# A change to a kernel

A Trainium2 kernel in Tile. Each change is traced through the code before it is run; then its result is given, and at the end why.

## The inputs

From the reference program:

~~~python
kernel_name = 'mk_prb_d1_jaxref_r8_d2275f'
_drawn_inputs = setup_inputs
def setup_inputs(seed: int=0):
    np.random.seed(seed)
    _w = jnp.asarray
    def _L0_attn_setup():
        import jax, jax.numpy as jnp
        import numpy as np
        B, S, E, H = (2, 256, 128, 8)
        DH = E // H
        F = DH // 2
        key = jax.random.key(seed)
        ks = jax.random.split(key, 7)
        sc = E ** (-0.5)
        return {'x': jax.random.normal(ks[0], (B, S, E), dtype=jnp.float32), 'Wq': jax.random.normal(ks[1], (E, E), dtype=jnp.float32) * sc, 'Wk': jax.random.normal(ks[2], (E, E), dtype=jnp.float32) * sc, 'Wv': jax.random.normal(ks[3], (E, E), dtype=jnp.float32) * sc, 'norm_w': jnp.ones((H, DH), dtype=jnp.float32), 'Wo': jax.random.normal(ks[4], (E, E), dtype=jnp.float32) * sc, 'bo': jnp.zeros((E,), dtype=jnp.float32), 'diff_weight': jnp.float32(0.2)}
    _L0_attn_in = _L0_attn_setup()
    def _L0_ffn_setup():
        import jax, jax.numpy as jnp
        import numpy as np
        D_MODEL, FF_DIM = (128, 256)
        N_SHARED, N_ROUTED, TOP_K = (1, 8, 2)
        BATCH, SEQ = (2, 256)
        key = jax.random.key(seed)
        ks = jax.random.split(key, 8)
        init = lambda k, shape: jax.random.normal(k, shape, jnp.float32) * 0.02
        x = jax.random.normal(ks[0], (BATCH, SEQ, D_MODEL), jnp.float32)
        Wg = init(ks[1], (D_MODEL, N_ROUTED))
        Ws1 = init(ks[2], (D_MODEL, FF_DIM))
        Ws3 = init(ks[3], (D_MODEL, FF_DIM))
        Ws2 = init(ks[4], (FF_DIM, D_MODEL))
        We1 = init(ks[5], (N_ROUTED, D_MODEL, FF_DIM))
        We3 = init(ks[6], (N_ROUTED, D_MODEL, FF_DIM))
        We2 = init(ks[7], (N_ROUTED, FF_DIM, D_MODEL))
        return {'x': x, 'Wg': Wg, 'Ws1': Ws1, 'Ws3': Ws3, 'Ws2': Ws2, 'We1': We1, 'We3': We3, 'We2': We2}
    _L0_ffn_in = _L0_ffn_setup()
    _d = {'L0_attn_x': _L0_attn_in['x'], 'L0_attn_Wq': _L0_attn_in['Wq'], 'L0_attn_Wk': _L0_attn_in['Wk'], 'L0_attn_Wv': _L0_attn_in['Wv'], 'L0_attn_norm_w': _L0_attn_in['norm_w'], 'L0_attn_Wo': _L0_attn_in['Wo'], 'L0_attn_bo': _L0_attn_in['bo'], 'L0_attn_diff_weight': _L0_attn_in['diff_weight'], 'L0_ffn_Wg': _L0_ffn_in['Wg'], 'L0_ffn_Ws1': _L0_ffn_in['Ws1'], 'L0_ffn_Ws3': _L0_ffn_in['Ws3'], 'L0_ffn_Ws2': _L0_ffn_in['Ws2'], 'L0_ffn_We1': _L0_ffn_in['We1'], 'L0_ffn_We3': _L0_ffn_in['We3'], 'L0_ffn_We2': _L0_ffn_in['We2']}
    _x0 = _d['L0_attn_x']
    _d['L0_attn_x'] = jax.random.normal(jax.random.fold_in(jax.random.key(seed), 1), (8, 512, 128), dtype=_x0.dtype)
    del _x0
    return _d
def setup_inputs(seed=0):
    import zlib
    import numpy as np
    out = dict(_drawn_inputs(seed))
    spreads = {'L0_attn_norm_w': (1.0, 0.2), 'L0_attn_bo': (0.0, 0.1)}
    factors = {'L0_ffn_Wg': 8.0,
     'L0_ffn_Ws1': 8.0,
     'L0_ffn_Ws3': 8.0,
     'L0_ffn_Ws2': 8.0,
     'L0_ffn_We1': 8.0,
     'L0_ffn_We3': 8.0,
     'L0_ffn_We2': 8.0}
    for name, (base, spread) in spreads.items():
        noise = np.random.default_rng([zlib.crc32(name.encode()), seed]).standard_normal(out[name].shape)
        drawn = base * np.exp(spread * noise) if base else spread * noise
        out[name] = jnp.asarray(drawn.astype(out[name].dtype))
    for name, factor in factors.items():
        out[name] = (out[name] * factor).astype(out[name].dtype)
    return out
~~~

## The kernel

This version passes the check below. Parts that the changes do not touch are left out, as marked.

~~~python
import math
from collections import deque
from contextlib import ExitStack
import concourse.bass as bass
import concourse.tile as tile
from concourse import mybir
from concourse.ap import dram_disjoint_views
from concourse.masks import make_identity, make_upper_triangular
from concourse._compat import with_exitstack
F32 = mybir.dt.float32
F32R = mybir.dt.float32r
I32 = mybir.dt.int32
AF = mybir.ActivationFunctionType
ALU = mybir.AluOpType
AX = mybir.AxisListType
PSUM = bass.MemoryType.PSUM
P = 128
H, DH, F = 8, 16, 8
LN_EPS = 1e-05
RMS_EPS = 1.1920928955078125e-07
TOP_K, N_SHARED = 2, 1
HH = 2 * H
STACK = 4 * F
SHIFT = STACK
WHOLE = 64
# ... lines 26 to 45 left out
):
    nc = tc.nc
    B, S, E = x.shape
    NT = S // P
    NE, _, FF = We1.shape
    NF = FF // P
    OUT_SCALE = 0.5 / (N_SHARED + TOP_K)
    TILES = B * NT
    BLOCKS = TOP_K * TILES + NE
    QUAD = 4
    QUADS = BLOCKS // QUAD
    assert BLOCKS % QUAD == 0
    const = ctx.enter_context(tc.tile_pool(name="const", bufs=1))
    p1 = ctx.enter_context(tc.tile_pool(name="p1", bufs=1))
    p2 = ctx.enter_context(tc.tile_pool(name="p2", bufs=2))
    p3 = ctx.enter_context(tc.tile_pool(name="p3", bufs=3))
    p4 = ctx.enter_context(tc.tile_pool(name="p4", bufs=4))
    p12 = ctx.enter_context(tc.tile_pool(name="p12", bufs=12))
    p9 = ctx.enter_context(tc.tile_pool(name="p9", bufs=9))
    ps_1 = ctx.enter_context(tc.tile_pool(name="ps_1", bufs=1, space=PSUM))
    ps_3 = ctx.enter_context(tc.tile_pool(name="ps_3", bufs=3, space=PSUM))
    dram = ctx.enter_context(tc.tile_pool(name="dram", bufs=1, space=bass.MemoryType.DRAM))
    def small_psum(name):
        return ps_3.tile([P, S], F32, tag="mm", name=name)
    SENT = E + 4
    def load_x(b, name, queue=nc.sync):
        xt = p9.tile([P, NT, SENT], F32, tag="x", name=f"{name}_{b}")
        queue.dma_start(out=xt[:, :, :E], in_=x[b].rearrange("(p t) e -> p t e", t=NT))
        return xt
    sent = {0: load_x(0, "xn")}
    WIDE = 2 * FF + NF * E
    def early(name, *widths):
        t = p12.tile([P, WIDE], F32, tag="w", name=name)
        begin = [sum(widths[:i]) for i in range(len(widths) + 1)]
        return [t[:, i:j] for i, j in zip(begin, begin[1:])]
# ... lines 81 to 84 left out
    for i, w in enumerate((Wq, Wk, Wv, Wo)):
        (nc.scalar if i < 2 else nc.sync).dma_start(out=w_raw[:, i, :], in_=w)
    for b in range(1, B):
        sent[b] = load_x(b, "xn", nc.scalar if b < 3 else nc.sync)
    xn = {b: t[:, :, :E] for b, t in sent.items()}
    minus_half = const.tile([P, NT], F32, name="minus_half")
    nc.gpsimd.memset(minus_half, -0.5)
    ident = const.tile([P, P], F32, name="ident")
# ... lines 93 to 97 left out
    wg = const.tile([P, NE], F32, name="wg")
    nc.sync.dma_start(out=wg, in_=Wg)
    LONG = H * S
    noughts = dram.tile([2, LONG], F32, name="noughts")
    dw = const.tile([P, 1], F32, name="dw")
    nw = const.tile([P, 1], F32, name="nw")
    bo_b = const.tile([P, E], F32, name="bo_b")
    s1 = const.tile([P, FF], F32, name="s1")
    s3 = const.tile([P, FF], F32, name="s3")
    s2 = const.tile([P, NF, E], F32, name="s2")
    def later_loads():
        nc.sync.dma_start(
            out=noughts.rearrange("a (p e) -> (a p) e", e=2 * LONG // P), in_=zeros[:, : 2 * LONG // P]
        )
        nc.sync.dma_start(out=dw, in_=diff_weight.partition_broadcast(P))
        nc.sync.dma_start(out=nw, in_=norm_w.rearrange("h (e o) -> (h e) o", o=1))
        nc.sync.dma_start(out=bo_b, in_=bo.partition_broadcast(P))
        nc.sync.dma_start(out=s1, in_=Ws1)
        nc.sync.dma_start(out=s3, in_=Ws3)
        nc.sync.dma_start(out=s2, in_=Ws2.rearrange("(c p) d -> p c d", p=P))
        nc.sync.dma_start(out=results[TOP_K * T + BLOCKS * P :, :], in_=zeros[0:1, :])
    experts = dram.tile([NE * P, WIDE], F32, name="experts")
    T = B * S
    slots = dram.tile([BLOCKS * P, SENT], F32, name="slots")
    results = dram.tile([TOP_K * T + BLOCKS * P + 1, E], F32, name="results")
    rev = const.tile([P, NE], F32, name="rev")
# ... lines 124 to 126 left out
    for i in range(2):
        vals.append(const.tile([P, NT, H, 32], F32, name=f"vals{i}"))
        qst.append(const.tile([P, H, S], F32R, name=f"qst{i}"))
        kst.append(const.tile([P, H, S], F32R, name=f"kst{i}"))
# ... lines 131 to 139 left out
    def later_constants():
        nc.gpsimd.memset(qst[1].bitcast(F32), 0.0)
        nc.gpsimd.memset(kst[1].bitcast(F32), 1.0)
        nc.gpsimd.memset(ones, 1.0)
        for e in range(NE):
            nc.gpsimd.memset(rev[:, e : e + 1], float(NE - e))
    state = {b: {} for b in range(B)}
    def norm(b):
        xt = xn[b]
        stats = p2.tile([P, NT, 6], F32, tag="stats", name=f"stats_{b}")
        both = p2.tile([P, NT, 2], F32, tag="both", name=f"both_{b}")
# ... lines 151 to 154 left out
        rstd = p2.tile([P, NT], F32, tag="rstd", name=f"rstd_{b}")
        nc.vector.tensor_scalar(rstd, both[:, :, 1], LN_EPS, None, ALU.add)
        nc.gpsimd.tensor_tensor(rstd, rstd, minus_half, ALU.pow)
        yield
        for t in range(NT):
            (nc.gpsimd if b else nc.vector).tensor_scalar(
                xt[:, t, :], xt[:, t, :], both[:, t, 0:1], rstd[:, t : t + 1], ALU.subtract, ALU.mult
            )
        yield
    def empty(q):
        fill = fills[q % 2]
        at = numbers_of["slot"][:, q * QUAD : (q + 1) * QUAD]
        nc.gpsimd.tensor_scalar(fill[:, :, E], at, float(TOP_K * T), None, ALU.add)
        nc.gpsimd.tensor_copy(fill[:, :, E + 1], at)
        nc.sync.dma_start(
            out=slots[q * QUAD * P : (q + 1) * QUAD * P, :].rearrange("(n p) e -> p n e", p=P), in_=fill
        )
        emptied.append(q)
    def turn(b):
        px = small_psum(f"px_{b}")
        for t in range(NT):
            nc.tensor.transpose(px[:, t * P : (t + 1) * P], xn[b][:, t, :], ident)
        xnT = p3.tile([P, S], F32, tag="xnT", name=f"xnT_{b}")
        return xnT, px
    gated = []
    pgs = []
    def gates(b, xnT):
        if not pgs:
            pgs.append(small_psum("pg"))
        for t in range(NT):
            i = b * NT + t
            nc.tensor.matmul(
                pgs[0][:, i * NE : (i + 1) * NE], xnT[:, t * P : (t + 1) * P], wg, start=True, stop=True
            )
    def norm_later(b):
        yield 0, 0
        yield "late"
        run(norm(b))
    def gates_later(rows):
        previous = None
        for b, ready_at in rows.items():
            while step < ready_at:
                yield 0, 0
            yield 1.35, 1
            if previous:
                gates(*previous)
            if b in state and "xnT" in state[b]:
                previous = b, state[b]["xnT"]
                continue
            xnT, px = turn(b)
            previous = b, xnT
            yield "late"
            nc.scalar.copy(xnT, px)
        yield 0.9, 0
        gates(*previous)
        yield "late"
        nc.scalar.activation(
            gate.rearrange("p t e -> p (t e)"), pgs[0][:, : TILES * NE], AF.Exp, scale=-1.0
        )
        held.pop()
        gated.append(True)
    share = const.tile([P, TOP_K, TILES], F32, name="share")
    expert_of = const.tile([P, BLOCKS], I32, name="expert_of")
    results_at = const.tile([P, BLOCKS], mybir.dt.uint32, name="results_at")
    def route():
        numbers = numbers_of["step"]
        wide = [P, TILES, NE]
        def temp(name, shape=wide):
            return const.tile(shape, F32, name=name)
        place = const.tile([P, TOP_K, TILES], mybir.dt.uint32, name="place")
        pauses = 0
        def pause():
            nonlocal pauses
            if pauses % 2 == 0:
                yield 0, 0
            yield ("soon", "late")[pauses % 2]
            pauses += 1
        yield from pause()
        nc.vector.tensor_scalar(gate, gate, 1.0, None, ALU.add)
        for half in range(2):
            yield from pause()
            some = gate[:, half * TILES // 2 : (half + 1) * TILES // 2, :]
            nc.vector.reciprocal(some, some)
        at, counts = early("at_counts", *[TILES * NE] * 2)
        at = at.rearrange("p (t e) -> p t e", e=NE)
        counts = counts.rearrange("p (e t) -> p e t", e=NE)
        (picked,) = early("picked", TOP_K * TILES * NE)
        picked = picked.rearrange("p (k t e) -> p k t e", k=TOP_K, e=NE)
        first = temp("first", [P, TILES])
        left = gate
        for k in range(TOP_K):
# ... lines 246 to 253 left out
            yield from pause()
            nc.vector.tensor_reduce(first, at, AX.X, ALU.max)
            nc.vector.tensor_tensor(
                picked[:, k], at, first.unsqueeze(2).to_broadcast(wide), ALU.is_equal
            )
        nc.gpsimd.tensor_tensor(at, picked[:, 0], picked[:, 1], ALU.add)
# ... lines 260 to 262 left out
        n = TILES * NE
        nc.tensor.matmul(pc[:, :n], before, flat, start=True, stop=True)
        nc.tensor.matmul(pc[:, n : 2 * n], ones[:, :P], flat, start=True, stop=True)
        yield "soon"
        total = temp("total", [P, TILES])
        nc.vector.tensor_tensor(total, share[:, 0, :], share[:, 1, :], ALU.add)
        nc.vector.reciprocal(total, total)
        for k in range(TOP_K):
            nc.vector.scalar_tensor_tensor(
                share[:, k, :], share[:, k, :], OUT_SCALE, total, ALU.mult, ALU.mult
            )
        yield "late"
        pauses = 0
        nc.vector.tensor_copy(
            counts, pc[:, n : 2 * n].rearrange("p (t e) -> p e t", e=NE)
        )
        ends = p2.tile([P, NE, TILES], F32, tag="h", name="ends")
# ... lines 280 to 294 left out
        steps = temp("steps", [P, TILES])
        nc.vector.tensor_scalar(steps, numbers[:, :TILES], float(P), None, ALU.mult)
        full = rest.rearrange("p t e -> p (t e)").rearrange("p (e t) -> p e t", e=NE)
        nc.vector.tensor_tensor(
# ... lines 299 to 309 left out
        past = p2.tile([P, BLOCKS, NE - 1], F32, tag="th", name="past")
# ... lines 311 to 318 left out
        nc.vector.tensor_copy(expert_of, owner)
        owned.append(True)
        yield "late"
        nc.vector.tensor_tensor(behind, behind, used, ALU.subtract)
        nc.vector.scalar_tensor_tensor(behind, behind, float(P), begin, ALU.mult, ALU.subtract)
# ... lines 324 to 333 left out
        slot = temp("slot_of", [P, TOP_K, TILES])
        for k in range(TOP_K):
            yield from pause()
            nc.vector.tensor_tensor(picked[:, k], picked[:, k], at, ALU.mult)
            nc.vector.tensor_reduce(slot[:, k, :], picked[:, k], AX.X, ALU.add)
            nc.vector.tensor_scalar(place[:, k, :], slot[:, k, :], 0.0, None, ALU.max)
        views = dram_disjoint_views(slots[:, :], TOP_K * TILES)
        def send(b, k, t):
            if k == t == 0:
                of_row = slice(b * NT, (b + 1) * NT)
                nc.gpsimd.tensor_scalar(sent[b][:, :, E], numbers_of["token"], float(b * S), None, ALU.add)
                nc.gpsimd.tensor_copy(sent[b][:, :, E + 1], slot[:, 0, of_row])
                nc.gpsimd.tensor_copy(sent[b][:, :, E + 2], share[:, 0, of_row])
# ... lines 347 to 350 left out
            nc.gpsimd.indirect_dma_start(
                out=views[TOP_K * i + k],
                out_offset=bass.IndirectOffsetOnAxis(ap=place[:, k, i : i + 1], axis=0),
                in_=sent[b][:, t, :],
                in_offset=None,
            )
            if (k, t) == (TOP_K - 1, NT - 1):
                rows_sent.append(b)
            if len(rows_sent) == B:
                routed.append(True)
                loads.extend(waiting)
        while len(emptied) < QUADS:
            yield 0, 0
        for b in range(B):
            for k in range(TOP_K):
                for t in range(NT):
                    errands.append(lambda b=b, k=k, t=t: send(b, k, t))
    blocks, done = {}, set()
    errands = deque()
# ... lines 370 to 373 left out
    mark = const.tile([1, 2], F32, name="mark")
    results_of = []
    owned, routed, fetched = [], [], []
    waiting = []
# ... lines 378 to 383 left out
    held = []
    combined = []
    def keep_expert(e):
        rows = slice(e * P, (e + 1) * P)
        nc.sync.dma_start(out=experts[rows, 0:FF], in_=We1[e])
        nc.sync.dma_start(out=experts[rows, FF : 2 * FF], in_=We3[e])
        nc.sync.dma_start(
            out=experts[rows, 2 * FF :].rearrange("p (c d) -> p c d", c=NF),
            in_=We2[e].rearrange("(c p) d -> p c d", p=P),
        )
    def in_blocks(out, rows, half):
        for i in range(2 * half, 2 * half + 2):
            some = slice(32 * i, 32 * i + 32)
            nc.sync.dma_start(
                out=out[some, :].rearrange("r (n e) -> r n e", e=32),
                in_=rows[:, some].rearrange("(n r) e -> r n e", r=32),
            )
    def fetch(q):
        xq = p3.tile([P, QUAD, SENT], F32, tag="xq", name=f"xq_{q}").rearrange("p n e -> p (n e)")
# ... lines 403 to 405 left out
        def take(half):
            in_blocks(xq[:, :S], these, half)
            if half:
                nc.sync.dma_start(
                    out=blocks[q][1], in_=these[:, E:].rearrange("(n p) e -> p n e", p=P)
                )
                landing.append(turns + 5)
        def load(n):
            w = p12.tile([P, WIDE], F32, tag="w", name=f"w_{q}_{n}")
# ... lines 415 to 424 left out
            if n == QUAD - 1:
                fetched.append(q)
                for half in range(2):
                    (loads if routed else waiting).append(lambda half=half: take(half))
        yield 0, 0
        yield "late"
        for n in range(0, QUAD, 2):
            loads.append(lambda n=n: (load(n), load(n + 1)))
    def swiglu(products, tag, name):
        yield 1.75, 2
        ph, pl = products()
        yield "soon"
        th = p2.tile([P, S], F32, tag="th", name=f"th_{name}")
        nc.scalar.activation(th, ph, AF.Tanh, scale=0.5)
        nc.vector.scalar_tensor_tensor(th, th, 1.0, ph, ALU.add, ALU.mult)
        yield "late"
        h = p2.tile([P, S], F32, tag=tag, name=f"h_{name}")
        nc.vector.tensor_tensor(h, th, pl, ALU.mult)
        return h
    def expert(q):
        yield 0, 0
        yield "late"
        tokens, sent_with, ws = blocks.pop(q)
        xT = p2.tile([P, S], F32, tag="xT", name=f"xT_{q}")
        nc.vector.transpose(xT, tokens)
        these = slice(q * QUAD, (q + 1) * QUAD)
        second = p2.tile([P, QUAD], F32, tag="rms", name=f"second_{q}")
        nc.vector.tensor_tensor(second, sent_with[:, :, 1], numbers_of["slot"][:, these], ALU.not_equal)
# ... lines 453 to 455 left out
        part = p4.tile([P, QUAD], F32, tag="part", name=f"part_{q}")
        nc.vector.tensor_tensor(part, second, sent_with[:, :, 3], ALU.mult)
        nc.vector.tensor_tensor(part, part, sent_with[:, :, 2], ALU.add)
        hs = []
        for c in range(NF):
            def products():
                pair = []
                for i in range(2):
                    ph = small_psum(f"ph_{q}_{c}_{i}")
                    for n in range(QUAD):
                        ns = slice(n * P, (n + 1) * P)
                        f = i * FF + c * P
                        nc.tensor.matmul(
                            ph[:, ns], ws[n][:, f : f + P], xT[:, ns], start=True, stop=True
                        )
                    pair.append(ph)
                return pair
            hs.append((yield from swiglu(products, "h", f"{q}_{c}")))
        yield 1.8, 1
        py = small_psum(f"py_{q}")
        for n in range(QUAD):
            ns = slice(n * P, (n + 1) * P)
            for c in range(NF):
# ... lines 479 to 481 left out
                )
        yield "late"
        y = p2.tile([P, QUAD, E], F32, tag="y", name=f"y_{q}")
        nc.scalar.copy(y.rearrange("p n e -> p (n e)"), py)
        if not results_of:
            results_of.extend(dram_disjoint_views(results[:, :], BLOCKS))
        def scatter(n):
            if n == 0:
                nc.gpsimd.tensor_tensor(
                    y, y, part.unsqueeze(2).to_broadcast([P, QUAD, E]), ALU.mult
                )
            j = q * QUAD + n
            nc.gpsimd.indirect_dma_start(
                out=results_of[j],
                out_offset=bass.IndirectOffsetOnAxis(ap=results_at[:, j : j + 1], axis=0),
                in_=y[:, n, :],
                in_offset=None,
            )
            if n == QUAD - 1:
                stored.add(q)
        for n in range(QUAD):
            errands.append(lambda n=n: scatter(n))
        done.add(q)
    def settle(b):
        st = state[b]
        st["sums"] = st.get("sums", 0) + 1
        if st["sums"] == 3:
            nc.sync.dma_start(out=out[b].rearrange("(p t) e -> p t e", t=NT), in_=st["r"])
            del state[b]
    def residual(b):
        st = state[b]
        yield 0, 0
        yield "late"
        def load():
            st["r"] = load_x(b, "r")[:, :, :E]
            if b >= AHEAD:
                st["s"] = p3.tile([P, QUAD, SENT], F32, tag="xq", name=f"s_{b}")[:, :, :E]
                nc.sync.dma_start(out=st["s"], in_=shared_sums[b].rearrange("(p t) e -> p t e", t=NT))
        loads.appendleft(load)
        while "r" not in st:
            yield 0, 0
        yield 0, 0
        yield "late"
        r = st["r"]
        nc.gpsimd.tensor_tensor(r, r, bo_b.unsqueeze(1).to_broadcast([P, NT, E]), ALU.add)
# ... lines 527 to 529 left out
    def combine(b):
# ... lines 531 to 534 left out
        for k in range(TOP_K):
            at = k * T + b * S
            pool, tag = ((p2, "y"), (p3, "xq"))[k]
            y = pool.tile([P, NT, (E, SENT)[k]], F32, tag=tag, name=f"ym_{b}_{k}")[:, :, :E]
# ... lines 539 to 544 left out
        for k, y in enumerate(ys):
            yield ("soon", "late")[k]
            (nc.vector, nc.gpsimd)[k].tensor_tensor(r, r, y, ALU.add)
        settle(b)
    def prepare(b):
        st = state[b]
        if "xnT" not in st:
            yield 0.45, 1
            st["xnT"], px = turn(b)
            yield "late"
            nc.scalar.copy(st["xnT"], px)
        xnT = st["xnT"]
        yield 1.75, 2
        pqs = [small_psum(f"pq_{b}_{i}") for i in range(2)]
        for i in range(2):
            nc.tensor.matmul(
                pqs[i],
                w_c[:, i].rearrange("p i f u -> p (i f u)") if b else w_rest[:, i],
                xnT,
                start=True,
                stop=True,
            )
        parts = []
        for i in range(2):
            yield ("soon", "late")[i]
            upper = p1.tile([P, S], F32R, tag=f"upper{i}", name=f"upper_{b}_{i}")
            nc.scalar.copy(upper, pqs[i])
            lower = p1.tile([P, S], F32R, tag=f"lower{i}", name=f"lower_{b}_{i}")
# ... lines 573 to 575 left out
        def no_shift():
            for half in range(2):
                nc.sync.dma_start(
                    out=q[64 * half + SHIFT : 64 * half + SHIFT + 2]
                    .bitcast(F32)
                    .rearrange("p u s -> p (u s)"),
                    in_=noughts,
                )
        def copy(part, i, s):
            row_of = (2 * part + s, part + 2 * s)[i]
            first = 0 if b else 2
            for half in range(2):
                (nc.scalar if b == 0 and i and part else nc.sync).dma_start(
                    out=(q, k)[i][64 * half + row_of : 64 * half + STACK : 4, first:, :].bitcast(F32),
                    in_=parts[i][part][64 * half : 64 * half + F * (H - first), :].bitcast(F32),
                )
        if b > 1:
            copies.append(no_shift)
        for part, i in ((0, 0), (0, 1), (1, 0), (1, 1)):
            for s in range(2):
                copies.append(lambda part=part, i=i, s=s: copy(part, i, s))
        yield 0.9, 1
        pv = small_psum(f"pv_{b}")
        for t in range(NT):
            nc.tensor.matmul(
                pv[:, t * P : (t + 1) * P],
                xnT[:, t * P : (t + 1) * P],
                w_t[:, 0, :],
                start=True,
                stop=True,
            )
        yield "late"
        nc.scalar.copy(
            vals[b % 2].rearrange("p t h e -> p (t h) e")[:, :, 0:DH],
            pv.rearrange("p (n e) -> p n e", e=DH),
        )
    ROWS = [slice(WHOLE * i, WHOLE * (i + 1)) for i in range(2)]
    apart = []
    def maxima(b, w):
        q, k = qst[b % 2], kst[b % 2]
        most = p2.tile([P, NT, 2, 2], F32, tag="most", name=f"most_{b}_{w}")
        for u in range(2):
            for t in range(NT):
                if apart:
                    for i in range(2):
                        sc = small_psum(f"mx_{b}_{w}_{u}_{t}_{i}")
                        nc.tensor.matmul(
                            sc,
                            q[ROWS[i], 2 * w + u, t * P : (t + 1) * P],
                            k[ROWS[i], 2 * w + u, :],
                            start=True,
                            stop=True,
                        )
                        nc.vector.tensor_reduce(
                            most[:, t, u, i : i + 1], sc, AX.X, ALU.max, negate=True
                        )
                    latest[:] = [most[0:1, t, u, :]]
                    yield
                    continue
                tag = "sc" if (b, w) == (0, 0) and t % 2 else "mx"
                sc = ps_1.tile([P, 2, S], F32, tag=tag, name=f"mx_{b}_{w}_{u}_{t}")
                for i in range(2):
                    nc.tensor.matmul(
                        sc[:, i, :],
                        q[ROWS[i], 2 * w + u, t * P : (t + 1) * P],
                        k[ROWS[i], 2 * w + u, :],
                        start=True,
                        stop=True,
                    )
                nc.vector.tensor_reduce(most[:, t, u, :], sc, AX.X, ALU.max, negate=True)
                latest[:] = [most[0:1, t, u, :]]
                yield
        parts = p2.tile([P, 2, 2, 2, NT], F32, tag="parts", name=f"parts_{b}_{w}")
# ... lines 649 to 654 left out
    turned = dram.tile([4 * B, 32, P], F32, name="turned")
    def into_queries(b, w, rows):
        n = rows.shape[0]
        for i in range(2):
            nc.sync.dma_start(
                out=qst[b % 2][64 * i + SHIFT : 64 * i + SHIFT + 2, 2 * w : 2 * w + 2, :].bitcast(F32),
                in_=rows[n // 2 * i : n // 2 * (i + 1), :],
            )
    def shift(b, w):
        if b == w == 0:
            parts = state[b].pop(("parts", w))
            pm = small_psum(f"pm_{b}_{w}")
            nc.tensor.transpose(pm[:32, :P], parts, ident)
            first = early("first_rows", P)[0][:32]
            nc.scalar.copy(first, pm[:32, :P])
            into_queries(b, w, first)
            return
        rows = p2.tile([P, 32], F32, tag="rows", name=f"rows_{b}_{w}")
        nc.vector.transpose(rows, state[b].pop(("parts", w)))
        all_rows = turned[4 * b + w]
        nc.sync.dma_start(out=all_rows.rearrange("c (k j) -> k c j", j=32), in_=rows)
        shifted.append(lambda: into_queries(b, w, all_rows))
    def scores(b, w, c, u):
        sc = ps_1.tile([P, 2, S], F32, tag="sc", name=f"sc_{b}_{w}_{c}_{u}")
        for i in range(2):
            nc.tensor.matmul(
                sc[:, i, :],
                kst[b % 2][ROWS[i], 2 * w + u, c * P : (c + 1) * P],
                qst[b % 2][ROWS[i], 2 * w + u, :],
                start=True,
                stop=True,
            )
        pe = p4.tile([P, 2, S], F32, tag="pe", name=f"pe_{b}_{w}_{c}_{u}")
        nc.scalar.activation(pe, sc, AF.Exp, scale=F**-0.5)
        return pe
    def weigh(b, w, c, pes):
        st = state[b]
        if c == 0:
            st["av"] = ps_1.tile([P, S], F32, tag="av", name=f"av_{b}_{w}")
# ... lines 694 to 703 left out
        if c == NT - 1:
            ov = st["ov", w] = p2.tile([P, S], F32, tag="ov", name=f"ov_{b}_{w}")
            nc.scalar.activation(ov, st["av"], AF.Identity, scale=sides)
    def shared_up(b, xnT):
        hs = []
        for c in range(NF):
            def products():
                pair = []
                for i, w in enumerate((s1, s3)):
                    ph = small_psum(f"ps_{b}_{c}_{i}")
                    nc.tensor.matmul(
                        ph, w[:, c * P : (c + 1) * P], xnT, start=True, stop=True
                    )
                    pair.append(ph)
                return pair
            hs.append((yield from swiglu(products, "hs", f"s_{b}_{c}")))
        return hs
    def shared(b):
        state[b]["h"] = yield from shared_up(b, state[b]["xnT"])
    def shared_down(b, hs):
        ph = small_psum(f"ph_{b}")
        for t in range(NT):
            ts = slice(t * P, (t + 1) * P)
            for i, left in enumerate(hs):
                nc.tensor.matmul(ph[:, ts], left[:, ts], s2[:, i, :], start=(i == 0), stop=(i == NF - 1))
        return ph
    def fold(b, w):
        st = state[b]
        yield 0.45, 1
        if w == 0:
            st["o"] = p2.tile([P, NT, H, DH], F32, tag="o", name=f"o_{b}")
        ov = st.pop(("ov", w))
        po = small_psum(f"po_{b}_{w}")
        for t in range(NT):
            nc.tensor.transpose(po[:, t * P : (t + 1) * P], ov[:, t * P : (t + 1) * P], ident)
        yield "late"
        pn = po.rearrange("p (n r) -> p n r", r=32)
        n = 4 * NT
        rec = p2.tile([P, n], F32, tag="rec", name=f"rec_{b}_{w}")
        nc.vector.reciprocal(rec, pn[:, :, DH])
        on = p2.tile([P, n, DH], F32, tag="on", name=f"on_{b}_{w}")
        nc.vector.tensor_tensor(
            on, pn[:, :, 0:DH], rec.unsqueeze(2).to_broadcast([P, n, DH]), ALU.mult
        )
        half = on.rearrange("p (t u i) e -> p t u i e", u=2, i=2)
        nc.gpsimd.tensor_tensor(
            st["o"][:, :, 2 * w : 2 * w + 2, :], half[:, :, :, 0], half[:, :, :, 1], ALU.add
        )
        st["folds"] = st.get("folds", 0) + 1
    heads = dram.tile([B, S, E], F32, name="heads")
    def conclude(b):
        st = state[b]
        o = st["o"].rearrange("p t h e -> p t (h e)")
        if b == B - 1:
            yield 0.45, 1
            pn = small_psum(f"pn_{b}")
            for t in range(NT):
                nc.tensor.transpose(pn[:, t * P : (t + 1) * P], o[:, t, :], ident)
            yield "soon"
            oT = p1.tile([P, S], F32, tag="oT", name=f"oT_{b}")
            nc.scalar.copy(oT, pn)
        else:
            yield 0, 0
            yield "soon"
            nc.sync.dma_start(out=heads[b].rearrange("(t p) e -> p t e", p=P), in_=o)
            yield 0, 0
            yield "soon"
            placed = p1.tile([P, S], F32, tag="placed", name=f"placed_{b}")
            for half in range(2):
                in_blocks(placed, heads[b], half)
            yield 0, 0
        yield "late"
        sq = p2.tile([P, 4 * NT, DH], F32, tag="on", name=f"sq_{b}").rearrange("p n e -> p (n e)")[:, :E]
        rms = p2.tile([P, NT], F32, tag="rms", name=f"rms_{b}")
        for t in range(NT):
            nc.vector.tensor_tensor_reduce(
                sq, o[:, t, :], o[:, t, :], 1.0 / E, RMS_EPS, ALU.mult, ALU.add, rms[:, t : t + 1]
            )
        nc.gpsimd.tensor_tensor(rms, rms, minus_half, ALU.pow)
        if b < B - 1:
            yield 0, 0
            yield "late"
            oT = p1.tile([P, S], F32, tag="oT", name=f"oT_{b}")
            nc.vector.transpose(oT, placed)
        yield 0.9, 1
        pz = small_psum(f"pz_{b}")
        for t in range(NT):
            ts = slice(t * P, (t + 1) * P)
            nc.tensor.matmul(pz[:, ts], oT[:, ts], w_t[:, 1, :], start=True, stop=True)
        yield "late"
        r = st["r"]
        for t in range(NT):
            nc.vector.scalar_tensor_tensor(
                r[:, t, :], pz[:, t * P : (t + 1) * P], rms[:, t : t + 1], r[:, t, :], ALU.mult, ALU.add
            )
        settle(b)
    shared_sums = dram.tile([B, S, E], F32, name="shared_sums")
    kept, done_ahead = [], []
    def shared_ahead(b):
        xnT = state[b].get("xnT")
        if xnT is None:
            yield 0.45, 1
            xnT, px = turn(b)
            yield "late"
            nc.scalar.copy(xnT, px)
        hs = yield from shared_up(b, xnT)
        yield 1.8, 1
        ph = shared_down(b, hs)
        yield "late"
        y = p2.tile([P, NT, E], F32, tag="y", name=f"ys_{b}")
        nc.scalar.copy(y.rearrange("p t e -> p (t e)"), ph)
        def keep():
            nc.sync.dma_start(out=shared_sums[b].rearrange("(p t) e -> p t e", t=NT), in_=y)
            kept.append(b)
        loads.appendleft(keep)
        done_ahead.append(b)
    def shared_out(b):
        st = state[b]
        yield 1.8, 1
        ph = shared_down(b, st["h"])
        yield "late"
        over.append(b)
        r = st["r"]
        nc.vector.tensor_tensor(r, ph.rearrange("p (t e) -> p t e", e=E), r, ALU.add)
        settle(b)
    STEPS = 4 * NT
    AHEAD = 1
    CATCH_UP = 2, 4, 6, 8
    MIX = 49
    EACH = 3.95
    LIGHT = 120
    ROOM = 3.6
    BANKS = 3
    jobs = []
    class Job:
        def __init__(self, first, last, pieces, part, ready, kept_off):
            self.first, self.last, self.left, self.part, self.ready = first, last, pieces, part, ready
            self.kept_off = kept_off
            self.next = None
        def go(self):
            self.next = next(self.part, None)
            if not isinstance(self.next, str):
                self.left -= 1
    def job(first, last, pieces, part, ready=None, kept_off=False):
        jobs.append(Job(first, last, pieces, part, ready or (lambda: True), kept_off))
    for b in range(3, B):
        job(b - 1, b - 1, 1, norm_later(b))
    job(2, 9, 8, gates_later({b: b + 1 for b in range(1, B)}))
    job(5, 18, 13, route(), lambda: gated)
    for b in range(B):
        at = STEPS * b
        st = state[b]
        if b == 1:
            job(1, 2, 2, prepare(b))
        elif b > 1:
            job(at - 16, at - 15, 3, prepare(b))
        if b < AHEAD:
            job(at + 5, at + 13, 2, shared(b), lambda b=b: len(over) == b)
            job(at + 12, at + 18, 1, shared_out(b), lambda st=st: "h" in st and "r" in st)
        else:
            n = int(13 + 5.3 * (b - AHEAD))
            job(n, n + 5, 4, shared_ahead(b), lambda b=b: len(done_ahead) == b - AHEAD)
        job(
            at + 3, at + 4, 1, residual(b), lambda b=b: len(rows_sent) >= b and (b < AHEAD or b in kept)
        )
        for w in range(4):
            n = at + 4 * w + (6 if (b, w) != (B - 1, 3) else 5)
            job(n, n + 1, 1, fold(b, w), lambda st=st, w=w: ("ov", w) in st)
        job(
            at + 17,
            at + 21,
            5 if b < B - 1 else 2,
            conclude(b),
            lambda st=st: st.get("folds") == 4 and "r" in st,
            kept_off=b < B - 1,
        )
    for q in range(QUADS):
        at = int(MIX + EACH * q)
        job(
            at - 5 if q > 1 else 0,
            at - 5,
            1,
            fetch(q),
            lambda q=q: (routed or (owned and q < 2)) and len(fetched) == q and (q < 3 or q - 3 in done),
        )
        job(at, at + 6, 4, expert(q), lambda q=q: len(landing) > q and turns >= landing[q])
    for b in range(B):
        at = int(MIX + EACH * QUADS + 3)
        job(
            at,
            at + b // 2,
            2,
            combine(b),
            lambda b=b: stored == set(range(QUADS)) and len(combined) >= b - 1,
        )
    def run(part):
        for _ in part:
            pass
    (before,) = early("before", P)
    numbers_of = {}
    fills = [
        early(f"fill{i}", QUAD * SENT)[0].rearrange("p (n e) -> p n e", e=SENT) for i in range(2)
    ]
    def count_up():
        make_upper_triangular(nc, before, diag=False)
        for name, shape, pattern, step in (
            ("step", [P, BLOCKS], [[1, BLOCKS]], 0),
            ("slot", [P, BLOCKS], [[P, BLOCKS]], 1),
            ("token", [P, NT], [[1, NT]], NT),
        ):
            (whole,) = early(f"{name}_i", shape[1])
            whole = whole.bitcast(I32)
            nc.gpsimd.iota(whole, pattern, base=0, channel_multiplier=step)
            t = numbers_of[name] = const.tile(shape, F32, name=name)
            nc.gpsimd.tensor_copy(t, whole)
        for f in fills:
            nc.gpsimd.memset(f, 0.0)
    tiles = iter([(b, w, n) for b in range(B) for w in range(4) for n in range(8)])
    streams = {}
    def next_maxima(n):
        for _ in range(n):
            found = next(tiles, None)
            if found is None:
                return
            b, w, k = found
            if k == 0:
                streams[b, w] = maxima(b, w)
            next(streams[b, w])
            if k == 7:
                run(streams.pop((b, w)))
                shift(b, w)
    with tc.manual_schedule():
        nc.scalar.activation(mark, minus_half[0:1, 0:2], AF.Exp)
        idle = small_psum("idle")
        some = kst[0][:, 2, :].bitcast(F32)
        def keep_clock():
            nc.tensor.matmul(idle, ident, some, start=True, stop=True)
        norms = {b: norm(b) for b in range(B)}
        next(norms[0])
        rows = const.tile([P, 5], F32, name="rows")
        rows_q, odd, rows_1, rows_k = (rows[:, i : i + 1] for i in range(4))
        signs = const.tile([P, 2], F32, name="signs")
        bits = partition.bitcast(I32)
        whole = early("bits", 3)[0].bitcast(I32)
        for i, n in enumerate((1, 0, 5)):
            nc.vector.tensor_scalar(
                whole[:, i : i + 1], bits, n, 1, ALU.logical_shift_right, ALU.bitwise_and
            )
        nc.vector.tensor_copy(rows[:, 0:3], whole)
        nc.vector.tensor_tensor(rows_k, odd, rows_1, ALU.mult)
        nc.vector.tensor_tensor(rows_k, odd, rows_k, ALU.subtract)
        for i, lower in enumerate((rows_q, rows_k)):
            nc.vector.tensor_scalar(signs[:, i : i + 1], lower, -2.0, 1.0, ALU.mult, ALU.add)
        run(norms[0])
        for _ in range(2):
            keep_clock()
        pw = ps_1.tile([P, S], F32, tag="av", name="pw")
        for i in range(4):
            nc.tensor.transpose(pw[:, i * P : (i + 1) * P], w_raw[:, i, :], ident)
        w_c = const.tile([P, 2, 2, F, H], F32, name="w_c")
        w_t = const.tile([P, 2, E], F32, name="w_t")
        for i in range(2):
            nc.vector.tensor_copy(
                four[:, i]
                .rearrange("p u (h c) -> p (u h) c", h=2)[:, :, :STACK]
                .rearrange("p n (f s) -> p n f s", s=4),
                pw[:, i * P : i * P + 4 * F]
                .rearrange("p (n f) -> p n f", f=F)
                .unsqueeze(3)
                .to_broadcast([P, 4, F, 4]),
            )
        xnT, px = turn(0)
        state[0]["xnT"] = xnT
        nc.scalar.copy(xnT, px)
        for i in range(2):
            w = pw[:, i * P : (i + 1) * P]
            nc.scalar.copy(
                w_rest[:, i]
                .rearrange("p (i c) -> p i c", i=2)[:, :, : F * (H - 2)]
                .rearrange("p i (f u) -> p i f u", f=F),
                w.rearrange("p (u i f) -> p i f u", i=2, f=F)[:, :, :, 2:],
            )
        def head(u, i):
            pd = small_psum(f"pd_{u}_{i}")
            nc.tensor.matmul(pd, four[:, i, u, :], xnT, start=True, stop=True)
            upper = p1.tile([P, S], F32R, tag=f"upper{i}", name=f"upper_{u}_{i}")
            nc.scalar.activation(
                upper, pd, AF.Identity, bias=rows_1 if i else 0.0, scale=signs[:, i : i + 1]
            )
            nc.vector.scalar_tensor_tensor(
                (qst, kst)[i][0][:, u, :], pd, (rows_q, rows_k)[i], upper.bitcast(F32), ALU.mult, ALU.add
            )
        for b in (1, 2):
            run(norms[b])
        later_loads()
        head(0, 0)
        head(0, 1)
        next_maxima(1)
        head(1, 0)
        next_maxima(1)
        head(1, 1)
        first = prepare(0)
        for _ in range(2):
            next(first)
        next(first)
        next(first)
        for i in range(2):
            w = pw[:, i * P : (i + 1) * P]
            nc.scalar.copy(w_c[:, i], w.rearrange("p (u i f) -> p i f u", i=2, f=F))
        nc.scalar.copy(w_t.rearrange("p i e -> p (i e)"), pw[:, 2 * P :])
        idle = ps_1.tile([P, S], F32, tag="av", name="idle")
        some = xnT
        next_maxima(1)
        state[1]["xnT"], px = turn(1)
        nc.scalar.copy(state[1]["xnT"], px)
        next_maxima(1)
        run(first)
        while copies:
            copies.popleft()()
        later_constants()
        next_maxima(1)
        keep_clock()
        next_maxima(1)
        gates(0, xnT)
        held.append(pgs[0])
        next_maxima(1)
        keep_clock()
        next_maxima(1)
        for _ in range(3):
            keep_clock()
        sides = const.tile([P, 1], F32, name="sides")
        nc.vector.memset(sides, 1.0)
        for i in (32, 96):
            nc.vector.tensor_scalar(sides[i : i + DH], dw[i : i + DH], -1.0, None, ALU.mult)
        keep = const.tile([P, 1], F32, name="keep")
        nc.vector.tensor_scalar(keep, dw, -1.0, 1.0, ALU.mult, ALU.add)
        nw_s = const.tile([P, 1], F32, name="nw_s")
        nc.vector.tensor_scalar(nw_s, nw, keep, None, ALU.mult)
        nc.vector.tensor_scalar(w_t[:, 1, :], w_t[:, 1, :], nw_s, None, ALU.mult)
        nc.gpsimd.tensor_scalar(bo_b, bo_b, keep, None, ALU.mult)
        nc.gpsimd.tensor_scalar(s2, s2, OUT_SCALE, None, ALU.mult)
        count_up()
        for q in range(0, QUADS, 2):
            loads.append(lambda q=q: (empty(q), empty(q + 1)))
        for e in range(NE):
            loads.append(lambda e=e: keep_expert(e))
        def keep_busy():
            nc.tensor.matmul(held[0][:, TILES * NE :], ident, s1[:, :], start=True, stop=True)
        def pieces(step):
            room, banks = ROOM if step < total else 99.0, BANKS - len(held)
            begun = []
            for j in sorted(jobs, key=lambda j: (j.last - j.left, j.first)):
                if step < j.first or (j.next is None and not j.ready()):
                    continue
                if j.kept_off and step % NT == 1:
                    continue
                j.next = j.next or next(j.part)
                cost, need = j.next
                late = step > j.last - j.left
                if need > banks or (cost > room + 0.5 * late and cost > 0 and not (late and begun == [])):
                    continue
                room -= cost
                banks -= need
                j.go()
                begun.append(j)
            return begun
        def follow(begun, when):
            for j in begun:
                if j.next == when:
                    j.go()
                    if j.next is None:
                        jobs.remove(j)
        total = STEPS * B
        pes = last = None
        step = 0
        while step < total + 1 or jobs or errands or loads:
            for second_half in range(2):
                if step < total:
                    b, r = divmod(step, STEPS)
                    w, c = divmod(r, NT)
                    pe = scores(b, w, c, second_half)
                    pes = [pe] if not second_half else pes + [pe]
                if shifted:
                    shifted.popleft()()
                if step >= LIGHT and not held:
                    held.append(small_psum("idle_late"))
                if turns < 9 or (turns < 17 and second_half) or LIGHT <= step < total:
                    keep_busy()
                next_maxima(1)
                turns += 1
                if errands:
                    if latest:
                        nc.gpsimd.tensor_copy(mark, latest.pop())
                    errands.popleft()()
                    if errands and not routed and not second_half and step % 3 == 0:
                        errands.popleft()()
                if copies and (turns % 3 or not loads):
                    copies.popleft()()
                elif loads:
                    loads.popleft()()
                if not second_half:
                    begun = pieces(step)
                    follow(begun, "soon")
                else:
                    follow(begun, "late")
                    if last is not None:
                        weigh(*last)
                    if turns in CATCH_UP:
                        keep_busy()
                        apart.append(True)
                        next_maxima(1)
                        apart.pop()
                    last = (b, w, c, pes) if step < total else None
            step += 1
_INS = [
    "L0_attn_x",
    "L0_attn_Wq",
    "L0_attn_Wk",
    "L0_attn_Wv",
    "L0_attn_norm_w",
    "L0_attn_Wo",
    "L0_attn_bo",
    "L0_attn_diff_weight",
    "L0_ffn_Wg",
    "L0_ffn_Ws1",
    "L0_ffn_Ws3",
    "L0_ffn_Ws2",
    "L0_ffn_We1",
    "L0_ffn_We3",
    "L0_ffn_We2",
]
_OUTS = [((8, 512, 128), "float32")]
def kernel(**inputs):
    import numpy as _np
    import concourse.bacc as _bacc
    import concourse.tile as _tile
    from concourse import mybir as _mybir
    from concourse.bass_utils import run_bass_kernel_spmd as _run
    nc = _bacc.Bacc("TRN2", target_bir_lowering=False, num_devices=1)
    arrays, args = {}, []
    for name in _INS:
        a = _np.ascontiguousarray(inputs[name])
        arrays[f"in_{name}_dram"] = a
        args.append(
            nc.dram_tensor(
                f"in_{name}_dram", a.shape, _mybir.dt.from_np(a.dtype), kind="ExternalInput"
            ).ap()
        )
    for i, (shape, dtype) in enumerate(_OUTS):
        dt = _mybir.dt.from_np(_np.dtype(dtype))
        args.append(nc.dram_tensor(f"out_{i}_dram", shape, dt, kind="ExternalOutput").ap())
    with _tile.TileContext(nc) as tc:
        kernel_body(tc, *args)
    r = _run(nc, [arrays], core_ids=[0])
    got = tuple(r.results[0][f"out_{i}_dram"] for i in range(len(_OUTS)))
    return got[0]
~~~

## The check

Each version is built for the chip and then run in the instruction-level simulator with its race detector on. The run must end, and the outputs must be finite and agree with the reference within bounds. A version can fail by a data race, a semaphore race, a deadlock, NaN or inf, wrong values, a read of memory that it has not written, or a refusal by the build. The simulator fills memory that was never written with NaN and refuses most reads of bytes that still belong to an earlier tile. Tile gives a tile its slot at its first write; tiles of one tag take their slots in the order in which the code first writes them, while other ready work may be reordered; a deadlock over slots is found when the kernel is built.

## Change 1, to the kernel above

~~~diff
--- before.py
+++ after.py
@@ -836,16 +836,16 @@
     BANKS = 3
     jobs = []
     class Job:
-        def __init__(self, first, last, pieces, part, ready, kept_off):
+        def __init__(self, first, last, pieces, part, ready, kept_off, lone):
             self.first, self.last, self.left, self.part, self.ready = first, last, pieces, part, ready
-            self.kept_off = kept_off
+            self.kept_off, self.lone = kept_off, lone
             self.next = None
         def go(self):
             self.next = next(self.part, None)
             if not isinstance(self.next, str):
                 self.left -= 1
-    def job(first, last, pieces, part, ready=None, kept_off=False):
-        jobs.append(Job(first, last, pieces, part, ready or (lambda: True), kept_off))
+    def job(first, last, pieces, part, ready=None, kept_off=False, lone=False):
+        jobs.append(Job(first, last, pieces, part, ready or (lambda: True), kept_off, lone))
     for b in range(3, B):
         job(b - 1, b - 1, 1, norm_later(b))
     job(2, 9, 8, gates_later({b: b + 1 for b in range(1, B)}))
@@ -868,7 +868,8 @@
         )
         for w in range(4):
             n = at + 4 * w + (6 if (b, w) != (B - 1, 3) else 5)
-            job(n, n + 1, 1, fold(b, w), lambda st=st, w=w: ("ov", w) in st)
+            last = n + (4 if b < B - 1 else 1)
+            job(n, last, 1, fold(b, w), lambda st=st, w=w: ("ov", w) in st, lone=b < B - 1)
         job(
             at + 17,
             at + 21,
@@ -1060,6 +1061,8 @@
                 j.next = j.next or next(j.part)
                 cost, need = j.next
                 late = step > j.last - j.left
+                if j.lone and room < ROOM and not late:
+                    continue
                 if need > banks or (cost > room + 0.5 * late and cost > 0 and not (late and begun == [])):
                     continue
                 room -= cost
~~~

### Trace

1. The diff, in order.
 - `Job.__init__` gains `lone` and stores it beside `kept_off`.
 - `job(...)` gains `lone=False` and passes it on.
 - The fold jobs get `last = n + 4` for b < B-1 (`n + 1` for b = 7), and `lone=b < B - 1`. This moves tags "ov", "o", "rec", "on" and one "mm" bank in program order.
 - `pieces` gains `if j.lone and room < ROOM and not late: continue`. No tensor operand changes.

2. Sizes: x is (8, 512, 128), so B = 8, NT = 4, STEPS = 16, total = 128. TILES = 32, BLOCKS = 72, QUADS = 18.

3. Names. `last = n + ...` in the job-building code binds the same local that the main loop uses as the pending `weigh` argument. Does a stale integer reach `weigh(*last)`? Before the loop stands `pes = last = None`, and `if last is not None` guards the call, so the integer is overwritten first. Inside `job` and `Job`, `last` is a parameter. Every `Job(...)` call goes through `job`, which supplies seven arguments. Closed.

4. Does the new `continue` corrupt a generator? It comes after `j.next = j.next or next(j.part)`. For fold that runs only `st = state[b]` up to `yield 0.45, 1`. The value stays in `j.next`, so the next step neither advances the part nor lowers `left`. The job is not put in `begun`, so `follow` does not touch it. `state[b]` still exists then: `settle` deletes it at three sums, and one of those comes from conclude, which needs `folds == 4`. This closes.

5. The main hazard is the slot of "ov", a p2 tag with two slots. In `weigh`, at c == NT-1, `ov = st["ov", w] = p2.tile(...)` is first written by the activation.
 - Scores of (b, w, 3) are issued at step at+4w+3. `last` is weighed one step later, in the second half of step at+4w+4.
 - ov two groups later is written in the second half of step at+4w+12, after `pieces` and both `follow` calls of that step.
 - The slot is freed by fold's four `nc.tensor.transpose(po..., ov..., ident)`, emitted by `go()` in the first half of its step.
 So fold may be begun as late as step at+4w+12. Any later, the new ov would wait for a reader that the code writes after it, and that can deadlock.

6. When does fold become unavoidable? n = at+4w+6 and last = at+4w+10 with left = 1, so `late = step > j.last - j.left` holds from step at+4w+10. From there the lone test no longer skips it. Steps +10, +11 and +12 remain: three tries. Before the change there were seven possible steps, n to n+6. The margin shrank, but it is positive; the question is whether all three can be refused.

7. First batch, by hand. pg is held, so banks = 3 - 1 = 2.
 - gates_later: at step 2 the piece runs with b = 1 already turned and then yields 0,0 because b = 2 waits for step 3. At step 3 that costs nothing and yields 1.35,1. Steps 4 to 9 turn b = 2 to 7, if each step admits it. Step 10 runs the 0.9,1 piece, with key 9.
 - Steps 6 to 9: gates has the smaller key and takes 1.35, so room is 2.25 < 3.6 and fold(0,0) is skipped as lone.
 - Step 10: fold(0,0) has key 10 - 1 = 9 and first 6, sorted after gates (9, 2). Gates leaves 1 bank and room 2.7. Fold needs 1 bank and 0.45, so it goes. shared(0) has key 11 and sorts later; route is not yet `gated`.
 ov(0,2) is written at step 12, so the slot is free by then in program order.
 - fold(0,1): n = 10, key 13, late at 14. shared(0), key 11, is a two-bank piece; even beside it one bank and 1.85 of room remain. ov(0,3) comes at step 16.

8. A middle batch in the shared_ahead phase, steps 13 to about 50: each of those jobs has pieces 0.45/1 (only where `xnT` is not there yet), 1.75/2, 1.75/2, 1.8/1 over roughly 5.3 steps, and `len(done_ahead) == b - AHEAD` lets only one run at once. Prepare for batch b+2 adds 0.45/1, 1.75/2, 0.9/1 at at+16 to at+18. fold(b,2) is late at at+18. A step with a two-bank piece plus a one-bank piece of earlier key leaves 0 banks and refuses fold once. Refusing it three times running needs a fresh pair on every step, and prepare has only three pieces, one of which is itself two-bank and cannot share with shared_ahead's two-bank piece. Not reached on these numbers.

9. The expert phase, from step 49: 5.3 of cost and 5 banks per quad every 3.95 steps, against 3.6 and 3 per step. Two experts can overlap as 1.8/1 plus 1.75/2 = 3.55 and 3 banks, which refuses fold. On the following step the first of them is finished and the second has its other two-bank piece, leaving one bank unless conclude (0.9/1) or prepare takes it. A third full step would need yet another overlap. Average demand, about 1.34 plus 0.36 for folds, prepare and conclude, is far below 3.6. When experts are backlogged through `landing`, their keys precede fold's, so this is the place where the margin is thinnest; it depends on lines of `fetch` and `expert` left out only for tile handling, not for cost.

10. Room after the last late piece: a refusal by cost needs 0.45 > room + 0.5, so room under -0.05. Late pieces may overdraw room by up to 0.5, yet with three banks the usual pair costs 3.55, so banks bind first. This agrees with step 9.

11. Can fold(b,1) pass fold(b,0), which creates `st["o"]`? Both cost 0.45/1, the w = 0 key is smaller by 4, and whenever w = 0 is refused as lone, or for banks or cost, w = 1 is no better placed: it becomes late later. Once w = 0 is taken, room is below ROOM and a non-late w = 1 is skipped. Order kept.

12. Consequences of later folds. fold(b,3) has n = at+18 and is late at at+22; conclude(b), five pieces with `step % NT == 1` kept off, then starts around at+23 and ends near at+30. o_{b+2} is first written at fold(b+2,0), not before at+38, and the "o" tag has two slots. `placed` and `oT` (p1) serve conclude(b+1) no sooner than at+34 or so. "rec" and "on" are written and read within one late section; `sq` likewise. None meets an unreleased slot.

13. PSUM: po is one "mm" tile, counted by `need`, and is read in the follow("late") of the same step, so the three-slot count is unchanged. The Trainium skill's PSUM page says same-bank use by two engines must be guarded; TensorE writes po and VectorE reads it as Tile-tracked accesses of one tile.

14. The tail: fold(6,3) has n = 114 and is late at 118; ov(7,1) is written at 120, so steps 118, 119 and 120 are open. From step 120 `held` takes one bank, leaving 2. Batch 7 folds keep `n + 1` and lone False. After total, room is 99, so `room < ROOM` cannot starve any job and the loop ends.

15. Weighing. The change only moves folds a few steps later in program order; values do not depend on it. The riskiest access is the first write of ov(b, w+2) at step at+4w+12 against fold(b,w)'s transposes. The line that closes it is `late = step > j.last - j.left`, which lifts the lone skip two steps before. The forecast is a pass; the residual risk is a slot deadlock if the expert backlog fills the banks on three successive steps.

Verdict before the run: it passes the check (chance of passing: 83 in 100).

### Result

The version deadlocked.

~~~text
DeadlockException: Deadlock detected!
Tile h_s_1_0_1131 (needed by I-1132, InstTensorTensor from kernel.py::442) is waiting for a slot of tag 'hs' of pool 'p2' (bufs=2); all of that tag's slots are held by h_s_0_0_1030, h_s_0_1_1074.
Tile ph_0_1154 (needed by I-1155, InstMatmult from kernel.py::728) is waiting for a slot of tag 'mm' of pool 'ps_3' (bufs=3); all of that tag's slots are held by ps_1_0_1_1098, ps_1_1_0_1150, ps_1_1_1_1152.
If the tiles on a line above must be live at the same time, raise bufs= for their tag or give some of them another tag.
  line 1158, in kernel: with _tile.TileContext(nc) as tc:
~~~

## Trying a fix

Both "hs" slots hold `h_s_0_0` and `h_s_0_1`, which only `shared_down` in `shared_out(0)` releases. `h_s_1_0`, of `shared_ahead(1)`, comes earlier in program order; `ph_0` needs an "mm" slot, while `ps_1_0_1` is read by the waiting I-1132. By the printed costs, without the change step 13 fits `shared_ahead(1)` (key 14, 1.75/2) and `shared_out(0)` (key 17, 1.8/1): room 0.05, banks 0. The fold's new `last` likely moves fold(0,1) to step 13 with key 13. It takes 0.45/1, `shared_ahead(1)` takes two banks, and `shared_out(0)` slips behind `h_s_1_0`. The repair tried here orders the jobs instead of relying on their sharing a step. `shared_ahead` jobs already follow one another through `done_ahead`; only the handover from `over` lacks a condition.

~~~diff
--- before.py
+++ after.py
@@ -863,5 +863,11 @@
         else:
             n = int(13 + 5.3 * (b - AHEAD))
-            job(n, n + 5, 4, shared_ahead(b), lambda b=b: len(done_ahead) == b - AHEAD)
+            job(
+                n,
+                n + 5,
+                4,
+                shared_ahead(b),
+                lambda b=b: len(over) == AHEAD and len(done_ahead) == b - AHEAD,
+            )
         job(
             at + 3, at + 4, 1, residual(b), lambda b=b: len(rows_sent) >= b and (b < AHEAD or b in kept)
~~~

`over` grows only after `shared_down` of batch 0 has been emitted, so every later "hs" write follows the reads that free its slots. `shared_out(0)` depends on nothing from `shared_ahead`, so the condition cannot form a circle. `shared_ahead(1)` likely starts at step 14 and ends around 16, beside `prepare(2)`; fold(0,2) is then late at 18, before ov(1,0) at 20. The remaining risk is another job order moved by the later folds, in the expert phase above all. Chance of passing: 77 in 100.

The patched version passed the check.

The pass confirms that the handover condition cures the fault for the check, and that no further deadlock or race shows there; the patched version was not run on a chip. It does not confirm the replayed step numbers. The later folds and the lone test stay whole. Given up is a shared step: `shared_ahead(1)` can no longer begin in the step of `shared_out(0)`, as the version before the change allowed. The printed code shows no other place to mend.

## Why change 1 failed

The rule, from the message and the check's slot rules: a tag's slots go to tiles in written order, and a slot stays held until its last readers have finished. Nothing in the code ordered the two users of tag `hs`. Before the change the step budget did: `fold(0,1)` went at step 10, so at step 13 `shared_out(0)` still fitted and emitted its matmuls before the late section of `shared_ahead(1)`.

On a chip. The build stops while the instructions are being ordered, so no program exists and nothing reaches a chip.

The trace in hindsight. Step 7 went wrong: "even beside it one bank and 1.85 of room remain" was used only to admit `fold(0,1)`. That pairing never comes: `shared(0)` runs at steps 11 and 12, where the lone test skips the fold because it is not yet late, and nothing asked which job the displaced fold would push out at step 13.

No step visited tag `hs`. Step 1 listed only the folds' own tags as moved, though a displaced fold also moves other jobs and their tags. Step 8 looked at `shared_ahead` only as an obstacle to folds, and step 12 checked only tags of the folds and of `conclude`, assuming that other jobs kept their order. Step 13 checked tag `mm` for `po` alone; the count by `need` holds only while each step's readers can be issued. Step 15's "only moves folds a few steps later" repeats that.

Step 7 also misread the gates' last piece: it is `yield 0.9, 0`, no bank, so one bank remains only after `fold(0,0)` takes its own. Step 9 put the thin margin in the expert phase; by the printed costs the order broke at step 13. Step 15 named a slot deadlock as residual risk, but on the wrong tag. The patched version keeps the later folds of batches 0 to 6 and passes, so their timing alone was not the fault; the missing order between `shared_out(0)` and `shared_ahead(1)` was.

To carry over. When a change moves a job in a budgeted scheduler like this one, replay the steps it leaves and enters with keys, room and banks, and check the order of every other pair of jobs that share a tag without a readiness test between them.
